# A change to a kernel

A Trainium2 kernel in raw Bass. Each change is traced through the code before it is run; then its result is given, and at the end why.

## The inputs

From the reference program:

~~~python
kernel_name = 'mk_vit_tower_d2_tok_img768_r4_fd49d6'
~~~

The reference program's inputs, by name, type and shape:

~~~text
x: float32 [8, 3, 64, 64]
L0_tok_W0: float32 [64, 48]
L0_tok_b0: float32 [64]
L0_tok_W1: float32 [64, 192]
L0_tok_b1: float32 [64]
L0_tok_W2: float32 [64, 768]
L0_tok_b2: float32 [64]
L0_tok_Wf: float32 [192, 192]
L0_tok_bf: float32 [192]
L0_tok_idx0: int32 [4096]
L0_tok_idx1: int32 [1024]
L0_tok_idx2: int32 [256]
L0_attn_w_in: float32 [576, 192]
L0_attn_w_out: float32 [192, 192]
L0_ffn_router_w: float32 [8, 192]
L0_ffn_w1: float32 [8, 192, 768]
L0_ffn_w2: float32 [8, 768, 192]
L1_attn_W_attn: float32 [192, 576]
L1_attn_b_attn: float32 [576]
L1_attn_P_q: float32 [192, 96]
L1_attn_P_k: float32 [192, 96]
L1_attn_P_v: float32 [192, 96]
L1_attn_W_back: float32 [96, 192]
L1_attn_W_proj: float32 [192, 192]
L1_attn_b_proj: float32 [192]
L1_ffn_Wr: float32 [8, 192]
L1_ffn_W1: float32 [8, 768, 192]
L1_ffn_b1: float32 [8, 768]
L1_ffn_W2: float32 [8, 192, 768]
L1_ffn_b2: float32 [8, 192]
L1_ffn_sW1: float32 [768, 192]
L1_ffn_sb1: float32 [768]
L1_ffn_sW2: float32 [192, 768]
L1_ffn_sb2: float32 [192]
~~~

## The kernel

This version passes the check below. Parts that the changes do not touch are left out, as marked.

~~~python
import concourse.bass as bass
import numpy as np
from concourse import mybir
from contextlib import ExitStack
F32 = mybir.dt.float32
BF16 = mybir.dt.bfloat16
F16 = mybir.dt.float16
I32 = mybir.dt.int32
U32 = mybir.dt.uint32
U8 = mybir.dt.uint8
ALU = mybir.AluOpType
ACT = mybir.ActivationFunctionType
AX = mybir.AxisListType
B, CH, IMG = 8, 3, 64
S, D = 256, 192
T = B * S
P = 128
NT = T // P
DC = D // 2
GP = 16
EMB = 64
H = 12
HD0 = D // H
DK = 96
HD1 = DK // H
E, FF = 8, 768
# ... lines 27 to 34 left out
    def __init__(self, eng, sem, turn=None, each=0):
        self.eng, self.sem, self.n, self.turn, self.each = eng, sem, 0, turn, each
# ... lines 37 to 42 left out
class Core:
    def __init__(self, nc, ctx):
        self.nc, self.ctx, self.sems, self.kept, self.done = nc, ctx, [], [], []
        self.h = self.sb("h", [P, NT, D], F32)
        self.ident = self.sb("ident", [P, P], F32)
# ... lines 48 to 50 left out
        self.scale = self.sb("scale", [P, 6], F32)
# ... lines 52 to 54 left out
    def sb(self, name, shape, dt=F32, ctx=None, side="left"):
        return (ctx or self.ctx).enter_context(self.nc.sbuf_tensor(name, shape, dt, side=side))
    def ps(self, name, shape, dt=F32, ctx=None):
        return (ctx or self.ctx).enter_context(self.nc.psum_tensor(name, shape, dt))
    def sem(self, name):
        self.sems.append(self.nc.alloc_semaphore(name))
        return self.sems[-1]
    def lasting(self, name):
        self.kept.append(self.nc.alloc_semaphore(name))
# ... lines 64 to 71 left out
    def reuse_semaphores(self, last=False):
# ... lines 73 to 77 left out
MATRICES = ("m0_w1", "m0_w2", "m1_w1", "m1_w2", "sh_w1", "sh_w2")
class Weigher:
    def __init__(self, c, a, tag, first, last, ctx, buffers=3, stage=None, places=None, pieces=None, early=0, shared=0):
        self.c, self.a, self.first, self.last = c, a, first, last
# ... lines 82 to 91 left out
        src = self.a[MATRICES[m]][e]
        rows, width = src.shape
        return self.places[self.place[n]][0:rows, 0:width], src, self.c.peaks[0:rows, m, e:e + 1]
    def load(self, sp, first=0, last=None):
# ... lines 96 to 104 left out
        src, _, out = self.piece(n)
        self.wait_staged(act, n)
        act.activation(src, src, ACT.Abs, accum_out=out).then_inc(self.weighed, 1)
    def weigh(self, dve, n):
        src, _, out = self.piece(n)
        self.wait_staged(dve, n)
        self.c.nc.vector.tensor_reduce(out, src, AX.X, ALU.max, apply_absolute_value=True)\
# ... lines 112 to 124 left out
        src, _, out = self.in_turn(i, q)
        dve.wait_ge(self.staged[q], i * 16 + 16)
        self.c.nc.vector.tensor_reduce(out, src, AX.X, ALU.max, apply_absolute_value=True)\
# ... lines 128 to 140 left out
        scale, unscale = self.c.scale[:, m], self.c.unscale[:, m]
# ... lines 142 to 146 left out
class Pieces:
    WIDTH = (2 * FF, FC * D)
    COUNT = 2 * E
# ... lines 150 to 163 left out
        self.high, self.low, self.framed, self.differed, self.lowered = (
            c.lasting(f"m0_{n}") for n in ("high", "low", "framed", "differed", "lowered"))
# ... lines 166 to 177 left out
        before = [m for m in range(n) if self.PLACE[m] == self.PLACE[n]]
# ... lines 179 to 183 left out
        ident = self.c.ident
# ... lines 185 to 188 left out
    def split_high(self, act, n):
        src, hi, lo, scale = self.piece(n)
        act.wait_ge(self.staged[self.PLACE[n]], 16 * self.PLACE[0:n + 1].count(self.PLACE[n]))
        act.activation(hi, src, ACT.Identity, scale=scale).then_inc(self.high, 1)
    def difference(self, pe, n, banks):
        src, hi, lo, scale = self.piece(n)
# ... lines 195 to 205 left out
        src, hi, lo, scale = self.piece(n)
# ... lines 207 to 209 left out
    def split_low(self, dve, n):
        src, hi, lo, scale = self.piece(n)
        dve.wait_ge(self.high, n + 1)
        self.c.nc.vector.scalar_tensor_tensor(lo, src, scale, hi, ALU.mult, ALU.subtract).then_inc(self.low, 1)
# ... lines 214 to 246 left out
def embed(c, a, scratch, out, proj, xnT, vf, views, scale_of, weigher):
    nc = c.nc
    XS = 4096.0
    EACH = 6
# ... lines 251 to 259 left out
        r0 = rest[:, T + pixels:T + pixels + 2 * B * EMB].rearrange("p (a b f) -> p a b f", a=2, b=B)
# ... lines 261 to 291 left out
        ordered, zeroed, cleared = c.sem("tok_ordered"), c.sem("tok_zeroed"), c.sem("tok_cleared")
        turned, kept, summed, shifted, planted, mixed, zkept, hkept, fused, measured = (
            c.sem(n) for n in ("tok_turned", "tok_kept", "tok_summed", "tok_shifted", "tok_planted", "tok_mixed",
                               "tok_zkept", "tok_hkept", "tok_fused", "tok_measured"))
        folded, wkept, sown, bkept, zset, crossed, widened, raised = (
            c.sem(f"tok_{n}") for n in ("folded", "wkept", "sown", "bkept", "zset", "crossed", "widened", "raised"))
        lower, upper = c.sem("tok_lower"), c.sem("tok_upper")
        chain = c.sem("tok_chain")
# ... lines 300 to 524 left out
                def take(i, m0, m1):
                    for m in range(m0, m1):
                        n = i * EACH + m
                        act.wait_ge(multiplied, n + 1)
                        if m < 4:
                            act.activation(qk_of(i, m), po[0:DC, n % 4, :].rearrange("p (b t) -> p b t", b=4), ACT.Copy,
                                           scale=1.0 / XS).then_inc(taken, 1)
                        else:
                            act.activation(v_of(i, m - 4), pair(po[:, n % 4]), ACT.Copy, scale=1.0 / XS)\
                               .then_inc(taken, 1)
# ... lines 535 to 752 left out
def attention0(c, a, scratch, out, proj, pieces, held):
# ... lines 754 to 756 left out
    with ExitStack() as s:
# ... lines 758 to 761 left out
        flat = room[:].rearrange("p b w -> p (b w)").bitcast(BF16)
# ... lines 763 to 771 left out
        with ExitStack() as s1:
# ... lines 773 to 800 left out
            NR, COUNT, LAST = 6, B * H * 2, 8
# ... lines 802 to 810 left out
            with ExitStack() as s2:
# ... lines 812 to 816 left out
                def score(pe, n, k, padded=None):
                    g, img = n % 3, k % B
                    if img < PADDED:
                        if img and padded:
                            pe.wait_ge(padded, 2 * img)
                        for qt in range(2):
                            for j in range(4):
                                r0, t0 = 32 * j, img * S
                                last = nc.tensor.matmul(pp[:, n % 2, j, qt * S:(qt + 1) * S],
                                                        pad[r0:r0 + HD0, g, t0 + qt * P:t0 + (qt + 1) * P],
                                                        pad[r0:r0 + HD0, 3 + g, t0:t0 + S], start=True, stop=True)
                        return last
                    load = k // B * LOADED + img - PADDED
                    if g == 0:
                        pe.wait_ge(loaded_heads[load % 2], 16 * (load // 2 + 1))
                    for j in range(4):
                        h = 4 * g + j
                        for qt in range(2):
                            last = nc.tensor.matmul(pp[:, n % 2, j, qt * S:(qt + 1) * S],
                                                    qkb[:, load % 2, h, qt * P:(qt + 1) * P],
                                                    qkb[:, load % 2, H + h, :], start=True, stop=True)
                    return last
                scored, read, chain, peaked, reduced, xrounded, lifted, padded, rounded, stored = (
                    c.sem(f"a0m_{n}") for n in ("scored", "read", "chain", "peaked", "reduced", "xrounded", "lifted",
                                                "padded", "rounded", "stored"))
                scored_again = c.sem("a0s_scored")
                with nc.Block(no_gpsimd_drain=True) as block:
# ... lines 844 to 872 left out
                    def _(act):
                        def pad_image(img):
                            t0 = img * S
# ... lines 876 to 883 left out
                        def round_image(img):
                            t0 = img * S
# ... lines 886 to 1041 left out
            with ExitStack() as s2:
# ... lines 1043 to 1046 left out
                vnow = c.sb("a0_vnow", [P, 2, 2, D], BF16, s2)
                copied = c.sem("a0c_copied")
                mxc = c.sb("a0_mxc", [P, B], F32, s2)
                pt = c.ps("a0_pt", [P, 3, 2, 2, S], F32, s2)
                pc = c.ps("a0_pc", [P, 2, 512], F32, s2)
                shifted = c.sem("a0c_shifted")
                raised, rounded, mixed = ([c.sem(f"a0c_{n}{j}") for j in range(3)]
                                          for n in ("raised", "rounded", "mixed"))
                taken = (c.sem("a0c_taken0"), c.sem("a0c_taken1"))
# ... lines 1056 to 1059 left out
                with nc.Block(no_gpsimd_drain=True) as block:
# ... lines 1061 to 1066 left out
                    def _(pe):
# ... lines 1068 to 1081 left out
                        def mix(i, n):
                            j, par = n % 3, n // 6
                            pe.wait_ge(rounded[j], i * 4 + n // 3 + 1)
                            if n % 6 == 0:
                                pe.wait_ge(copied, i * 2 + par + 1)
                                pe.wait_ge(taken[par], i)
                            for k in range(2):
                                h = 2 * (n % 6) + k
                                for qt in range(2):
                                    for kt in range(2):
                                        last = nc.tensor.matmul(
                                            pc[:, par, qt * D + h * HD0:qt * D + (h + 1) * HD0],
                                            at[:, j, k, kt, qt * P:(qt + 1) * P],
                                            vnow[:, par, kt, h * HD0:(h + 1) * HD0],
                                            start=(kt == 0), stop=(kt == 1))
                            last.then_inc(mixed[j], 1)
                        def turn(i, ahead):
                            for n in range(12):
                                if n + 3 < ahead:
                                    shift(i, n + 3)
                                mix(i, n)
# ... lines 1103 to 1115 left out
                    def _(act):
                        def turn(i):
                            for n in range(12):
                                j = n % 3
                                act.wait_ge(shifted, i * 12 + n + 1)
                                act.wait_ge(rounded[j], i * 4 + n // 3)
                                act.activation(e[:, j], pt[:, j], ACT.Exp, scale=col["s_s"]).then_inc(raised[j], 1)
# ... lines 1123 to 1126 left out
                    def _(dve):
                        v = nc.vector
                        def take(i, par):
                            for j in range(3):
                                dve.wait_ge(mixed[j], i * 4 + 2 * par + 2)
                            v.tensor_reduce(mxc[:, bass.ds(i * 2 + par, 1)], pc[:, par, 0:2 * D], AX.X, ALU.max,
                                            apply_absolute_value=True).then_inc(measured, 1)
                            v.tensor_copy(ctx0[:, bass.ds(i * 4 + 2 * par, 2), :],
                                          pc[:, par, 0:2 * D].rearrange("p (t d) -> p t d", t=2))\
                             .then_inc(taken[par], 1)
                        def fetch(i, par):
                            v.tensor_copy(vnow[:, par], vi[:, bass.ds(i * 4 + 2 * par, 2), :]).then_inc(copied, 1)
                        def turn(i, first=False, last=False):
                            for n in range(12):
                                j = n % 3
                                dve.wait_ge(raised[j], i * 4 + n // 3 + 1)
                                dve.wait_ge(mixed[j], i * 4 + n // 3)
                                v.tensor_scalar(at[:, j], e[:, j], MAGIC, MAGIC, ALU.add, ALU.subtract)\
                                 .then_inc(rounded[j], 1)
                                if n % 6 == 4:
                                    weigher.weigh_turn(dve, i, n // 6)
                                if n == 2 and not first:
                                    take(i - 1, 1)
                                    fetch(i, 1)
                                if n == 8:
                                    take(i, 0)
                                    if not last:
                                        fetch(i + 1, 0)
# ... lines 1155 to 1169 left out
            with ExitStack() as s2:
# ... lines 1171 to 1185 left out
                pb = c.ps("a0_pb", [P, 2, 1024], BF16, s2)
# ... lines 1187 to 1190 left out
                chain, peaked, reduced, rounded, turned, kept, taken, multiplied, ykept, scaled, lifted, summed, \
                    middled, squared, spread, rooted, inverted, raised, rdone, back, added, measured, warmed = (
# ... lines 1193 to 1197 left out
                with nc.Block(no_gpsimd_drain=True) as block:
# ... lines 1199 to 1208 left out
                    def _(pe):
                        def turn_context(g):
                            pe.wait_ge(rounded, g + 1)
                            if g >= 2:
                                pe.wait_ge(kept, g - 1)
                            for k in range(2):
                                for j in range(4):
                                    last = nc.tensor.transpose(
                                        pb[0:DC, g % 2, (4 * k + j) * P:(4 * k + j + 1) * P],
                                        ci[:, 4 * g + j, k * DC:(k + 1) * DC], c.identb[:])
                            last.then_inc(turned, 1)
# ... lines 1220 to 1389 left out
def experts(c, a, scratch, layer, total_d, prepared=None, following=None, back=None, pieces=None):
# ... lines 1391 to 1393 left out
    BIG, SMALL = 2 * T // (2 * P), E - 1
    MAXT = BIG + SMALL
    COLS = 2 * BIG + SMALL
# ... lines 1397 to 1399 left out
    NV, PARTS = 4, 3
    xn_d = scratch["xn"]
    W = 2 * FF
    with ExitStack() as s:
# ... lines 1404 to 1419 left out
        with ExitStack() as s1:
# ... lines 1421 to 1448 left out
            own = c.sb(f"{L}_own", [P, 2, MAXT], F32, s1)
# ... lines 1450 to 1510 left out
            with nc.Block(no_gpsimd_drain=True) as block:
# ... lines 1512 to 1707 left out
                def _(dve):
# ... lines 1709 to 1773 left out
                    def gates_of():
# ... lines 1775 to 1782 left out
                        flat = gates[:].rearrange("p k t -> p (k t)")
# ... lines 1784 to 1909 left out
        with ExitStack() as s1:
# ... lines 1911 to 1918 left out
            lowered, downed, stored = ((c.sem(f"{L}f_{n}0"), c.sem(f"{L}f_{n}1"))
# ... lines 1920 to 1922 left out
            pq = pu[:, MAXT % 2]
# ... lines 1924 to 2148 left out
class Shared:
# ... lines 2150 to 2171 left out
        self.py = c.ps("sh_py", [P, 2, 512], F32, ctx)
# ... lines 2173 to 2192 left out
    def prepare(self, pool, router):
# ... lines 2194 to 2207 left out
        bias, mine, own, scale = self.bb[:, 0:D], self.bb[:, D:D + 1], self.bb[:, D + 1:D + 2], self.bb[:, D + 2:]
# ... lines 2209 to 2215 left out
    def weights_high(self, act, i):
        src, dst, scale = self.matrices[i]
        act.wait_ge(self.loaded[i], 16)
        act.activation(dst[:, 0, :], src, ACT.Identity, scale=scale).then_inc(self.whigh, 1)
    def weights_low(self, dve, i):
        src, dst, scale = self.matrices[i]
# ... lines 2222 to 2263 left out
    def high(self, act, m):
# ... lines 2265 to 2282 left out
class Halves:
    WIDTH = (2 * FF, FC * D)
    COUNT, FRONT, RAW, PARTS = 2 * E, 7, 4, 3
# ... lines 2286 to 2291 left out
        self.highs, self.scaled, self.lowered = (c.sem(f"hv_{n}") for n in ("highs", "scaled", "lowered"))
# ... lines 2293 to 2303 left out
    def high(self, act, n):
        raw, parts, scale = self.tiles(n)
# ... lines 2306 to 2310 left out
        raw, parts, scale = self.tiles(n)
        act.wait_ge(self.highs, n + 1)
        act.activation(raw, raw, ACT.Identity, scale=scale).then_inc(self.scaled, 1)
    def low(self, pool, n):
        raw, parts, scale = self.tiles(n)
# ... lines 2316 to 2323 left out
class Folded:
    PARTS = 3
# ... lines 2326 to 2340 left out
        self.wscale, self.wunscale, self.vscale, self.sscale = (wsc[:, i:i + 1] for i in range(4))
    COUNT = 16 * 7
# ... lines 2343 to 2353 left out
    def copies(self, part, m):
        rows = DC + m
        src = self.wc1[0:rows, part, m, 0:2 * DK].rearrange("p (h d) -> p h d", h=2 * H)
# ... lines 2357 to 2375 left out
    def high(self, act, pq):
        act.wait_ge(self.folded, 3)
        act.activation(self.wo[0:DK, :], pq[0:DK, 2, 0:D], ACT.Copy).then_inc(self.wfolded, 1)
# ... lines 2379 to 2382 left out
        act.wait_ge(self.cleared, 1)
        for m in range(2):
            act.wait_ge(self.whigh, m + 1)
            act.activation(self.triple(0, m), self.copies(0, m), ACT.Copy).then_inc(self.copied, 1)
        act.wait_ge(self.wfolded, 1)
        act.wait_ge(self.copied, 4)
# ... lines 2389 to 2392 left out
    def low(self, dve, pq):
# ... lines 2394 to 2402 left out
        v.tensor_reduce(self.top[:, 2:3], self.top[:, 0:2], AX.X, ALU.max).then_inc(self.wpeaked, 1)
# ... lines 2404 to 2407 left out
        v.reciprocal(wscale, wunscale).then_inc(self.wscaled, 1)
        dve.wait_ge(self.wscaled, 1)
        v.tensor_scalar(self.vscale, wunscale, 1.0 / 4096.0, None, ALU.mult)
        v.tensor_scalar(self.sscale, wunscale, wunscale, 2.0 ** 20 / float(HD1) ** 0.5, ALU.mult, ALU.mult)
        link(v.tensor_scalar(self.mask[:], self.mask[:], wscale, wscale, ALU.mult, ALU.mult))
        for m in range(2):
            dve.wait_ge(self.whigh, m + 1)
            v.scalar_tensor_tensor(self.wc1[0:DC + m, 1, m, :], pq[0:DC + m, m, 0:3 * DK], wscale[0:DC + m],
                                   self.wc1[0:DC + m, 0, m, :], ALU.mult, ALU.subtract).then_inc(self.wlow, 1)
        dve.wait_ge(self.cleared, 1)
        for m in range(2):
            dve.wait_ge(self.wlow, m + 1)
            v.tensor_copy(self.triple(1, m), self.copies(1, m)).then_inc(self.copied, 1)
        dve.wait_ge(self.copied, 4)
def attention1(c, a, scratch, weights, back):
# ... lines 2423 to 2439 stand in the diff
            with ExitStack() as s2:
                st = c.sb("a1_st", [P, NT, 6], F32, s2)
                mv = c.sb("a1_mv", [P, NT, 2], F32, s2)
                sd = c.sb("a1_sd", [P, NT], F32, s2)
                rs = c.sb("a1_rs", [P, NT], F32, s2)
                xn = c.sb("a1_xn", [P, NT, D], F32, s2)
                xs = c.sb("a1_xs", [DC + 1, 2, 2, T], F16, s2)
                him = c.sb("a1_him", [P, 3, 512], F16, s2)
                pt = c.ps("a1_pt", [P, 4, 512], F32, s2)
                pq = c.ps("a1_pq", [P, 4, 512], F32, s2)
                (cleared, spread, rooted, normed, turned, xhigh, xlow, multiplied, masked, kept, vkept, chain) = (
# ... lines 2451 to 2454 left out
                EACH = 2 * GROUPS + 1
# ... lines 2456 to 2459 left out
                with nc.Block(no_gpsimd_drain=True) as block:
                    @block.sync
                    def _(sp):
                        for n in range(4):
                            halves.fetch(sp, n)
                        weigher.load(sp)
                        for n in range(Halves.FRONT - 1):
                            halves.store(sp, n)
                            halves.fetch(sp, n + 4)
                    @block.gpsimd
                    def _(pool):
# ... lines 2471 to 2478 stand in the diff
                    @block.tensor
                    def _(pe):
                        def turn_rows(g):
                            pe.wait_ge(normed, 2 * g + 2)
                            if g >= 4:
                                pe.wait_ge(xlow, g - 3)
                            for k in range(2):
                                for j in range(2):
                                    last = nc.tensor.transpose(
                                        pt[0:DC, g % 4, k * S + j * P:k * S + (j + 1) * P],
                                        xn[:, 2 * g + j, k * DC:(k + 1) * DC], c.ident[:])
                            last.then_inc(turned, 1)
                        def project(i, z0=0, z1=EACH):
                            pe.wait_ge(xlow, 2 * i + 2)
                            for z in range(z0, z1):
                                n = i * EACH + z
                                if n >= 4:
                                    if is_v(n - 4):
                                        pe.wait_ge(vkept, (n - 4) // EACH + 1)
                                    else:
                                        pe.wait_ge(kept, scores_before(n - 4) + 1)
# ... lines 2500 to 2522 left out
                        pe.wait_ge(cleared, 2)
# ... lines 2524 to 2535 left out
                    def _(act):
# ... lines 2537 to 2540 left out
                        def x_high(g):
                            act.wait_ge(turned, g + 1)
# ... lines 2543 to 2545 left out
                        def take(i, z0=0, z1=EACH):
                            for z in range(z0, z1):
                                n = i * EACH + z
                                act.wait_ge(multiplied, n + 1)
                                if z < 2 * GROUPS:
                                    r, u = z // GROUPS, scores_before(n)
                                    if u >= 3:
                                        act.wait_ge(kept, u - 2)
                                    act.activation(him[:, u % 3, :], pq[:, n % 4, :], ACT.Identity,
                                                   bias=rowc[:, 2 + r:3 + r], scale=rowc[:, r:r + 1])\
                                       .then_inc(masked, 1)
                                    if z % 3 == 2 and 2 * i + z // 3 < Halves.FRONT:
                                        halves.scale(act, 2 * i + z // 3)
# ... lines 2559 to 2567 stand in the diff
                        root(1)
                        take(0, 0, 2)
                        root(2)
                        take(0, 2, 4)
                        root(3)
                        for g in range(2, 4):
                            x_high(g)
                        take(0, 4)
                        for g in range(4, 6):
                            x_high(g)
                        take(1)
# ... lines 2579 to 2582 left out
                        act.wait_ge(vkept, 4)
                    @block.vector
                    def _(dve):
# ... lines 2586 to 2598 left out
                        def norm(q):
                            dve.wait_ge(rooted, q + 1)
                            link(v.reciprocal(rs[:, 4 * q:4 * q + 4], sd[:, 4 * q:4 * q + 4]))
                            for t in range(4 * q, 4 * q + 4):
                                v.tensor_scalar(xn[:, t, :], c.h[:, t, :], mv[:, t, 0:1], rs[:, t:t + 1],
                                                ALU.subtract, ALU.mult).then_inc(normed, 1)
# ... lines 2605 to 2610 left out
                        def take(i, z0=0, z1=2 * GROUPS):
                            for z in range(z0, z1):
                                n = i * EACH + z
                                r, g, u = z // GROUPS, z % GROUPS, scores_before(n)
                                dve.wait_ge(masked, u + 1)
                                v.scalar_tensor_tensor((qs, ks)[r][:, g, i * 512:(i + 1) * 512], pq[:, n % 4, :],
                                                       DOWN, him[:, u % 3, :], ALU.mult, ALU.subtract)\
                                 .then_inc(kept, 1)
# ... lines 2619 to 2644 left out
                        dve.wait_ge(kept, 8 * GROUPS)
            with ExitStack() as s2:
# ... lines 2647 to 2650 left out
                LATE = 5
                SPANS = ((0, LATE), (LATE, B))
                sent = (c.sem("a1r_sent0"), c.sem("a1r_sent1"))
                moved = c.sem("a1r_moved")
                def put_rows(sp, part):
                    t0, t1 = (img * S for img in SPANS[part])
                    sp.dma_start(rows_d[:, t0:t1], rows[:, t0:t1]).then_inc(moved, 16)
                def take_rows(sp, part):
                    t0, t1 = (img * S for img in SPANS[part])
                    sp.wait_ge(moved, 16 * (part + 1))
                    for j in range(4):
                        n = j * PARTS * GROUPS
                        sp.dma_start(qs[32 * j + KS:32 * j + KS + PARTS, :, t0:t1],
                                     rows_d[n:n + PARTS * GROUPS, t0:t1].rearrange("(r g) t -> r g t", r=PARTS))\
                          .then_inc(sent[part], 16)
                def diagonal(bank):
                    return bank.rearrange("p (x c) -> p x c", c=S)[:, :, 0:P]
                def both(major):
# ... lines 2669 to 2677 stand in the diff
                    def bank(part):
                        img0, img1 = SPANS[part]
                        return pa[0:PARTS * H, HOMES[part]].rearrange("r a b -> r (a b)").bitcast(F16)[
                            :, 0:(img1 - img0) * S]
                    with nc.Block(no_gpsimd_drain=True) as block:
                        def split_maxima(eng, g, link, part):
# ... lines 2684 to 2691 left out
                            for r in range(2):
                                link(g.tensor_copy(third(r), top))
                                link(g.tensor_tensor(top, top, third(r), ALU.subtract))
                            g.tensor_copy(third(2), top).then_inc(split, 1)
                        @block.sync
                        def _(sp):
                            for n in range(Halves.FRONT - 1, Halves.COUNT):
                                halves.store(sp, n)
                                halves.fetch(sp, n + 4)
                                if n == Halves.COUNT - 4:
                                    sp.wait_ge(kept, 1)
                                    put_rows(sp, 0)
                                if n == Halves.COUNT - 3:
# ... lines 2705 to 2736 stand in the diff
                        @block.tensor
                        def _(pe):
                            def score(n):
                                j, img, g = n % 2, n // GROUPS, n % GROUPS
                                pe.wait_ge(read[j], n // 2)
                                if n == LAST[0] + 5:
                                    pe.wait_ge(kept, 1)
                                for qt in range(2):
                                    for hh in range(4):
                                        r0, at0 = 32 * hh, img * S
                                        nc.tensor.matmul(pa[:, j, hh, qt * P:(1 + 2 * qt) * P],
                                                         qs[r0:r0 + KS, g, at0 + qt * P:at0 + (qt + 1) * P],
                                                         ks[r0:r0 + KS, g, at0:at0 + P * (qt + 1)],
                                                         start=(qt == 0), stop=False)
                                for hh in range(4):
                                    last = nc.tensor.matmul(diagonal(pa[:, j, hh]), c.identb[:], both(0),
                                                            start=False, stop=True)
                                last.then_inc(scored, 1)
                            def turn_maxima(part):
                                img0, img1 = SPANS[part]
                                pe.wait_ge(split, part + 1)
# ... lines 2758 to 2763 left out
                                last.then_inc(turned, 1)
# ... lines 2765 to 2770 left out
                        def _(dve):
                            v = nc.vector
                            link = Chain(dve, chain).link
                            def maxima(n):
                                j, img, g = n % 2, n // GROUPS, n % GROUPS
                                dve.wait_ge(scored, n + 1)
                                for qt in range(2):
                                    last = v.tensor_reduce(
                                        neg[:, img, qt, 4 * g:4 * g + 4], pa[:, j, :, qt * P:(1 + 2 * qt) * P],
                                        AX.X, ALU.max, negate=True)
                                last.then_inc(read[j], 1)
                            def keep_maxima(part):
                                t0, t1 = (img * S for img in SPANS[part])
                                dve.wait_ge(turned, part + 1)
                                v.tensor_copy(rows[:, t0:t1], bank(part)).then_inc(kept, 1)
                            for n in range(GROUPS * B):
                                maxima(n)
                            dve.wait_ge(split, 1)
                            split_maxima(dve, v, link, 1)
# ... lines 2790 to 2808 stand in the diff
                        put_rows(sp, 1)
# ... lines 2810 to 2823 stand in the diff
                                                     qs[r0:r0 + KS + PARTS, g, at0 + kt * P:at0 + S],
                                                     start=(kt == 0), stop=False)
                            for hh in range(HG):
# ... lines 2827 to 2926 stand in the diff
            py = c.ps("a1_py", [P, 4, 512], F32, s1)
            turned, kept, multiplied, added, oneset, measured = (
                c.sem(f"a1o_{n}") for n in ("turned", "kept", "multiplied", "added", "oneset", "measured"))
            c.retire()
            with nc.Block(no_gpsimd_drain=True) as block:
                @block.tensor
                def _(pe):
                    for g in range(4):
                        for j in range(4):
                            t = 4 * g + j
                            last = nc.tensor.transpose(pt[0:DK, g, j * P:(j + 1) * P],
                                                       cx[:, t].rearrange("p h d -> p (h d)"), c.ident[:])
                        last.then_inc(turned, 1)
                    pe.wait_ge(oneset, 1)
                    for t in range(NT):
                        pe.wait_ge(kept, t // 4 + 1)
# ... lines 2943 to 2947 left out
                def _(act):
                    for g in range(4):
                        act.wait_ge(turned, g + 1)
                        act.activation(cT[0:DK, g * 512:(g + 1) * 512], pt[0:DK, g, :], ACT.Copy).then_inc(kept, 1)
                @block.vector
                def _(dve):
                    nc.vector.memset(cT[DK:DK + 1, :], 1.0).then_inc(oneset, 1)
# ... lines 2955 to 2965 left out
def program(nc, a, out, scratch):
    with ExitStack() as ctx:
        c = Core(nc, ctx)
        split = ExitStack()
# ... lines 2970 to 2982 left out
        c.reuse_semaphores(last=True)
def interpolation(n_in, n_out):
# ... lines 2985 to 2987 left out
    high = np.minimum(low + 1, n_in - 1)
# ... lines 2989 to 3078 left out
~~~

## The check

Each version is built for the chip and then run in the instruction-level simulator with its race detector on. The run must end, and the outputs must be finite and agree with the reference within bounds. A version can fail by a data race, a semaphore race, a deadlock, NaN or inf, wrong values, a read of memory that it has not written, or a refusal by the build. The simulator fills memory that was never written with NaN and refuses most reads of bytes that still belong to an earlier tile. The race detector takes semaphore waits and drains, with what follows from them, as order. Queue order serves between TensorE's matmuls and transposes, except in the row-tile case below; on another engine it does not order a compute instruction's write after an earlier compute instruction's read, whatever the distance. It also counts as data races, when nothing orders them, two engines on one PSUM bank and 32-partition quadrant, reads included; two matmuls from different row tiles of one tiling mode into one bank and quadrant; and two Pool instructions in which different Q7 cores both read or both write the same 16 partitions, the cores being counted from each operand's start partition. A wait on an engine's compute instruction covers its earlier compute instructions. Most reads of SBUF or PSUM bytes last written under another tensor's name are refused, padding included.

## Change 1, to the kernel above

~~~diff
--- before.py
+++ after.py
@@ -2423,17 +2423,23 @@
     nc = c.nc
     PARTS = 3
     KS = PARTS * HD1
-    VW = PARTS * HD1 + 1
+    VW = HD1 + 1
+    COLS = 4 * 32
     XS, DOWN, ROW = 4096.0, 2.0 ** -22, float(2 ** 15)
     PRODUCTS = ((0, 0), (0, 1), (1, 0))
     GROUPS = H // 4
     wo, rowc, mask, wch, wc1 = weights.wo, weights.rowc, weights.mask, weights.wch, weights.wc1
     vscale, sscale = weights.vscale, weights.sscale
     with ExitStack() as s:
-        vv = c.sb("a1_vv", [P, NT, H, HD1], F32, s)
-        vp = c.sb("a1_vp", [P, NT, H, VW], BF16, s)
+        vv = c.sb("a1_vv", [P, NT, GROUPS * (COLS + VW)], F32, s)
         cx = c.sb("a1_cx", [P, NT, H, HD1], F32, s)
         halves = Halves(c, a, scratch, s)
+        def columns_of(t, h):
+            first = h // 4 * COLS + h % 4 * 32
+            return vv[:, t, first:first + 32]
+        def own(t0, t1, d0, d1):
+            return vv[:, t0:t1, :].rearrange("p t (u x) -> p t u x", u=GROUPS)[:, :, :, 0:COLS]\
+                .rearrange("p t u (j x) -> p t u j x", j=4)[:, :, :, :, d0:d1]
         with ExitStack() as s1:
             qs = c.sb("a1_qs", [P, GROUPS, T], F16, s1)
             ks = c.sb("a1_ks", [P, GROUPS, T], F16, s1)
@@ -2471,8 +2477,11 @@
                         pool.memset(xs[DC:DC + 1, 0, 1, :], XS).then_inc(cleared, 1)
                         pool.memset(xs[DC:DC + 1, 1, 1, :], 0.0).then_inc(cleared, 1)
                         pool.wait_ge(cleared, 2)
-                        pool.memset(vp[:, :, :, VW - 1:VW], 1.0).then_inc(cleared, 1)
+                        pool.memset(vv[:], 0.0).then_inc(cleared, 1)
                         pool.wait_ge(cleared, 3)
+                        for u in range(GROUPS):
+                            pool.memset(own(0, NT, HD1, VW)[:, :, u], 1.0).then_inc(cleared, 1)
+                        pool.wait_ge(cleared, 3 + GROUPS)
                         for n in range(Halves.FRONT - 1):
                             halves.low(pool, n)
                         weigher.reduce(pool)
@@ -2559,9 +2568,12 @@
                                     elif z % 3 == 0 and 2 * i + z // 3 < Halves.FRONT:
                                         halves.high(act, 2 * i + z // 3)
                                 else:
-                                    act.activation(vv[:, 4 * i:4 * i + 4],
-                                                   pq[:, n % 4, 0:4 * DK].rearrange("p (t h d) -> p t h d", t=4, h=H),
-                                                   ACT.Identity, scale=vscale).then_inc(vkept, 1)
+                                    act.wait_ge(cleared, 3)
+                                    src = pq[:, n % 4, 0:4 * DK].rearrange("p (t u j d) -> p t u j d", t=4, u=GROUPS, j=4)
+                                    for u in range(GROUPS):
+                                        last = act.activation(own(4 * i, 4 * i + 4, 0, HD1)[:, :, u], src[:, :, u],
+                                                              ACT.Identity, scale=vscale)
+                                    last.then_inc(vkept, 1)
                         root(0)
                         for g in range(2):
                             x_high(g)
@@ -2669,9 +2681,8 @@
                     return mask[:, major:major + 1, :].to_broadcast([P, 2, P])
                 with ExitStack() as s3:
                     pa = c.ps("a1_pa", [P, 2, 4, 512], F32, s3)
-                    scored, chain, split, turned, kept, cast, less, pchain, warm = (
-                        c.sem(f"a1m_{n}") for n in ("scored", "chain", "split", "turned", "kept", "cast", "less",
-                                                    "pchain", "warm"))
+                    scored, chain, split, turned, kept, pchain, warm = (
+                        c.sem(f"a1m_{n}") for n in ("scored", "chain", "split", "turned", "kept", "pchain", "warm"))
                     read = (c.sem("a1m_read0"), c.sem("a1m_read1"))
                     LAST = [GROUPS * img1 - 1 for _, img1 in SPANS]
                     HOMES = (1 - LAST[0] % 2, 0)
@@ -2705,32 +2716,20 @@
                                     take_rows(sp, 0)
                         @block.scalar
                         def _(act):
-                            def cast_v(r):
-                                act.wait_ge(less, r)
-                                act.activation(vp[:, :, :, r * HD1:(r + 1) * HD1], vv[:], ACT.Copy).then_inc(cast, 1)
                             for n in range(Halves.FRONT, Halves.COUNT):
-                                if n - Halves.FRONT < PARTS:
-                                    cast_v(n - Halves.FRONT)
                                 halves.high(act, n)
                                 halves.scale(act, n)
                                 if n == Halves.COUNT - 4:
                                     t0, t1 = (img * S for img in SPANS[0])
                                     act.wait_ge(turned, 1)
                                     act.activation(rows[:, t0:t1], bank(0), ACT.Copy).then_inc(kept, 1)
-                            act.wait_ge(cast, PARTS)
                             act.wait_ge(kept, 2)
                             act.activation(parts[0:1, 0, 0, 0, 0, 0:1], neg[0:1, 0, 0, 0:1], ACT.Exp)\
                                .then_inc(warm, 1)
                             act.wait_ge(warm, 1)
                         @block.gpsimd
                         def _(pool):
-                            def less_v(r):
-                                pool.wait_ge(cast, r + 1)
-                                nc.gpsimd.tensor_tensor(vv[:], vv[:], vp[:, :, :, r * HD1:(r + 1) * HD1], ALU.subtract)\
-                                  .then_inc(less, 1)
                             for n in range(Halves.FRONT - 1, Halves.COUNT):
-                                if 0 < n - Halves.FRONT + 1 < PARTS:
-                                    less_v(n - Halves.FRONT)
                                 if n == Halves.COUNT - 5:
                                     split_maxima(pool, nc.gpsimd, Chain(pool, pchain).link, 0)
                                 halves.low(pool, n)
@@ -2790,19 +2789,15 @@
                             keep_maxima(1)
                             dve.wait_ge(kept, 2)
                 HG = 3
-                LIFT = float(2 ** 15)
+                UNITS = H // HG
                 e = c.sb("a1_e", [P, 4, HG, 3 * P], F32, s2)
-                hl = c.sb("a1_hl", [P, 4, 2, HG, 3 * P], F16, s2)
-                vnow = c.sb("a1_vnow", [P, 2, 2, H, VW], BF16, s2)
-                copied = c.sem("a1c_copied")
-                vsum = c.sb("a1_vsum", [P, 2, 12, HD1], F32, s2)
-                inv = c.sb("a1_inv", [P, 2, 12], F32, s2)
+                flat = c.sb("a1_flat", [P, 2, S], F32, s2)
+                inv = c.sb("a1_inv", [P, 2, 2, 4, GROUPS], F32, s2)
                 pb = c.ps("a1_pb", [P, 2, HG, 512], F32, s2)
-                pc = c.ps("a1_pc", [P, 2, 512], F32, s2)
-                scored, summed, inverted = (c.sem(f"a1c_{n}") for n in ("scored", "summed", "inverted"))
-                raised, taken, high = ((c.sem(f"a1c_{n}0"), c.sem(f"a1c_{n}1")) for n in ("raised", "taken", "high"))
-                mixed, lowered = ([c.sem(f"a1c_{n}{b}") for b in range(4)] for n in ("mixed", "lowered"))
-                turns = B // 2
+                pc = c.ps("a1_pc", [P, 2, 2, S], F32, s2)
+                scored, mixed, copied, turned, inverted, taken = (
+                    c.sem(f"a1c_{n}") for n in ("scored", "mixed", "copied", "turned", "inverted", "taken"))
+                raised = (c.sem("a1c_raised0"), c.sem("a1c_raised1"))
                 with nc.Block(no_gpsimd_drain=True) as block:
                     @block.sync
                     def _(sp):
@@ -2810,14 +2805,15 @@
                         take_rows(sp, 1)
                     @block.tensor
                     def _(pe):
-                        def score(i, n):
-                            j, at0 = n % 2, i * 2 * S + (n // 4) * S
-                            if n % 4 == 0 and 2 * i + n // 4 in (0, LATE):
-                                pe.wait_ge(sent[0 if i == 0 else 1], 16 * 4)
-                            pe.wait_ge(raised[j], i * 4 + n // 2)
+                        def score(n):
+                            j, img = n % 2, n // UNITS
+                            at0 = img * S
+                            if n % UNITS == 0 and img in (0, LATE):
+                                pe.wait_ge(sent[0 if img == 0 else 1], 16 * 4)
+                            pe.wait_ge(raised[j], n // 2)
                             for kt in range(2):
                                 for hh in range(HG):
-                                    h = HG * (n % 4) + hh
+                                    h = HG * (n % UNITS) + hh
                                     r0, g = 32 * (h % 4), h // 4
                                     nc.tensor.matmul(pb[:, j, hh, 2 * kt * P:(2 + kt) * P],
                                                      ks[r0:r0 + KS + PARTS, g, at0 + kt * P:at0 + (kt + 1) * P],
@@ -2827,100 +2823,67 @@
                                 last = nc.tensor.matmul(diagonal(pb[:, j, hh]), c.identb[:], both(1),
                                                         start=False, stop=True)
                             last.then_inc(scored, 1)
-                        def mix(i, n):
-                            pe.wait_ge(lowered[n % 4], i * 2 + n // 4 + 1)
-                            if n % 4 == 0:
-                                pe.wait_ge(copied, i * 2 + n // 4 + 1)
-                            if n % 2 == 0:
-                                pe.wait_ge(taken[n // 2 % 2], i * 2 + n // 4)
-                            for hh in range(HG):
-                                h = HG * (n % 4) + hh
-                                for qt in range(2):
-                                    first = (qt * 6 + h % 6) * VW
-                                    for kt in range(qt + 1):
-                                        blk = qt if kt == 0 else 2
-                                        for r in range(2):
-                                            last = nc.tensor.matmul(
-                                                pc[:, n // 2 % 2, first:first + VW],
-                                                hl[:, n % 4, r, hh, blk * P:(blk + 1) * P],
-                                                vnow[:, n // 4, kt, h, :],
-                                                start=(kt == 0 and r == 0), stop=(kt == qt and r == 1))
-                            last.then_inc(mixed[n % 4], 1)
-                        def turn(i, ahead):
-                            for n in range(8):
-                                if n + 2 < ahead:
-                                    score(i, n + 2)
-                                if n >= 1:
-                                    mix(i, n - 1)
-                                elif i >= 1:
-                                    mix(i - 1, 7)
-                        score(0, 0)
-                        score(0, 1)
-                        for i in range(turns - 1):
-                            turn(i, 10)
-                        turn(turns - 1, 8)
-                        mix(turns - 1, 7)
+                        def mix(n):
+                            img = n // UNITS
+                            pe.wait_ge(raised[n % 2], n // 2 + 1)
+                            if n % UNITS == 0 and img >= 2:
+                                pe.wait_ge(copied, img - 1)
+                            for kt in range(2):
+                                for hh in range(HG):
+                                    h = HG * (n % UNITS) + hh
+                                    r0 = 32 * (h % 4)
+                                    last = nc.tensor.matmul(pc[r0:r0 + 32, img % 2, 0, kt * P:S],
+                                                            columns_of(2 * img + kt, h),
+                                                            e[:, n % 4, hh, 2 * kt * P:(2 + kt) * P],
+                                                            start=(kt == 0 and h < 4), stop=(kt == 1 and h >= H - 4))
+                            last.then_inc(mixed, 1)
+                        def turn_context(img):
+                            pe.wait_ge(copied, img + 1)
+                            if img >= 2:
+                                pe.wait_ge(taken, 2 * (img - 1))
+                            for t in range(2):
+                                last = nc.tensor.transpose(pc[:, img % 2, 1, t * P:(t + 1) * P],
+                                                           flat[:, img % 2, t * P:(t + 1) * P], c.ident[:])
+                            last.then_inc(turned, 1)
+                        score(0)
+                        score(1)
+                        for n in range(UNITS * B):
+                            if n + 2 < UNITS * B:
+                                score(n + 2)
+                            mix(n)
+                            if n % UNITS == 0 and n > 0:
+                                turn_context(n // UNITS - 1)
+                        turn_context(B - 1)
                     @block.scalar
                     def _(act):
-                        def turn(i):
-                            for n in range(8):
-                                j = n % 2
-                                act.wait_ge(scored, i * 8 + n + 1)
-                                act.wait_ge(lowered[n % 4], i * 2 + n // 4)
-                                act.activation(e[:, n % 4], pb[:, j, :, 0:3 * P], ACT.Exp, scale=sscale).then_inc(raised[j], 1)
-                                if n % 4:
-                                    act.wait_ge(raised[j], i * 4 + n // 2 + 1)
-                                    act.wait_ge(mixed[n % 4], i * 2 + n // 4)
-                                    act.activation(hl[:, n % 4, 0], e[:, n % 4], ACT.Copy, scale=LIFT)\
-                                       .then_inc(high[1], 1)
-                        turn(0)
-                        for i in range(1, turns):
-                            turn(i)
+                        scale = act.alloc_register("a1_scale")
+                        act.reg_load(scale, sscale[0:1, :].bitcast(I32))
+                        for n in range(UNITS * B):
+                            act.wait_ge(scored, n + 1)
+                            if n >= 4:
+                                act.wait_ge(mixed, n - 3)
+                            act.activation(e[:, n % 4], pb[:, n % 2, :, 0:3 * P], ACT.Exp, scale=scale)\
+                               .then_inc(raised[n % 2], 1)
                     @block.vector
                     def _(dve):
                         v = nc.vector
-                        def split_high(i, n):
-                            dve.wait_ge(raised[0], i * 4 + n // 2 + 1)
-                            dve.wait_ge(mixed[n % 4], i * 2 + n // 4)
-                            v.tensor_scalar(hl[:, n % 4, 0], e[:, n % 4], LIFT, None, ALU.mult).then_inc(high[0], 1)
-                        def split_low(i, n):
-                            if n % 4:
-                                dve.wait_ge(high[1], i * 6 + 3 * (n // 4) + n % 4)
-                            else:
-                                dve.wait_ge(high[0], i * 2 + n // 4 + 1)
-                            v.scalar_tensor_tensor(hl[:, n % 4, 1], e[:, n % 4], LIFT, hl[:, n % 4, 0],
-                                                   ALU.mult, ALU.subtract).then_inc(lowered[n % 4], 1)
-                        def take(i, m):
-                            j = m % 2
-                            for b in range(2):
-                                dve.wait_ge(mixed[2 * j + b], i * 2 + m // 2 + 1)
-                            src = pc[:, j, 0:12 * VW].rearrange("p (t d) -> p t d", t=12)
-                            v.tensor_reduce(vsum[:, j],
-                                            src[:, :, 0:VW - 1].rearrange("p t (r d) -> p t d r", r=PARTS),
-                                            AX.X, ALU.add).then_inc(summed, 1)
-                            v.reciprocal(inv[:, j], src[:, :, VW - 1]).then_inc(inverted, 1)
-                            dve.wait_ge(summed, i * 4 + m + 1)
-                            dve.wait_ge(inverted, i * 4 + m + 1)
-                            out = cx[:, bass.ds(i * 4 + 2 * (m // 2), 2), 6 * j:6 * j + 6, :]
-                            v.tensor_tensor(out, vsum[:, j].rearrange("p (t h) d -> p t h d", t=2),
-                                            inv[:, j].rearrange("p (t h) -> p t h", t=2).unsqueeze(3)
-                                            .to_broadcast([P, 2, 6, HD1]), ALU.mult).then_inc(taken[j], 1)
-                        def turn(i):
-                            for img in range(2):
-                                v.tensor_copy(vnow[:, img], vp[:, bass.ds(i * 4 + 2 * img, 2), :, :])\
-                                 .then_inc(copied, 1)
-                            for n in range(8):
-                                if n % 4 == 0:
-                                    split_high(i, n)
-                                split_low(i, n)
-                                if n % 2 == 1 and n > 2:
-                                    take(i, n // 2 - 1)
-                            take(i, 3)
-                        turn(0)
-                        for i in range(1, turns):
-                            turn(i)
-                        dve.wait_ge(taken[0], 2 * turns)
-                        dve.wait_ge(taken[1], 2 * turns)
+                        for img in range(B):
+                            j = img % 2
+                            dve.wait_ge(mixed, UNITS * (img + 1))
+                            v.tensor_copy(flat[:, j, :], pc[:, j, 0, :]).then_inc(copied, 1)
+                            dve.wait_ge(turned, img + 1)
+                            rows_of = pc[:, j, 1, :].rearrange("p (t j x) -> p t j x", t=2, j=4)[:, :, :, 0:GROUPS * VW]\
+                                .rearrange("p t j (u d) -> p t j u d", u=GROUPS)
+                            for t in range(2):
+                                last = v.reciprocal(inv[:, j, t], rows_of[:, t, :, :, HD1])
+                            last.then_inc(inverted, 1)
+                            dve.wait_ge(inverted, img + 1)
+                            for t in range(2):
+                                v.tensor_tensor(cx[:, 2 * img + t].rearrange("p (u j) d -> p j u d", j=4),
+                                                rows_of[:, t, :, :, 0:HD1],
+                                                inv[:, j, t].unsqueeze(3).to_broadcast([P, 4, GROUPS, HD1]),
+                                                ALU.mult).then_inc(taken, 1)
+                        dve.wait_ge(taken, 2 * B)
         with ExitStack() as s1:
             cT = c.sb("a1_cT", [DK + 1, T], F32, s1)
             pt = c.ps("a1_ptt", [P, 4, 512], F32, s1)
~~~

### Trace

1. Hunks in order.
- H1: `VW` goes from 25 to 9; `COLS` = 128; `vv` becomes [P, 16, 3·(128+9) = 411] F32; `vp` is removed; views `columns_of` and `own` are added.
- H2: Pool zeroes all of `vv`, then writes three memsets of ones; `cleared` runs to 6.
- H3: ScalarE writes V through `own` in three activations, after `cleared` ≥ 3; `vkept` is incremented on the last.
- H4–H5: `cast`, `less`, `cast_v`, `less_v` are removed.
- H6: `hl`, `vnow`, `vsum` go; `flat` is new; `pc` becomes [P, 2, 2, 256] F32; new semaphores.
- H7: `score` is re-indexed by n = 0..31.
- H8: new `mix`, `turn_context`, an Exp with a register scale, a new VectorE loop.

2. Layout of `vv`. HD1 = 8, GROUPS = 3. `own` splits 411 into three blocks of 137 and keeps the first 128, so head h = 4u+j lies at 137u + 32j + 0..7, its one at +8. `columns_of` starts at 128g + 32j, with g = h//4. Is the stride mismatch, 128 against 137, a fault? The head's data relative to its window starts at 137g − 128g = 9g: offsets 0..8, 9..17, 18..26, all under 32. Does a neighbour intrude? Window g=1, j=0 covers 128..159; the last data of u=0 ends at 104, head 4 is at 137..145, the next at 169. Window g=2, j=0 covers 256..287; u=1, j=3 is 233..241, head 8 is 274..282. Window h=11 covers 352..383, data 370..378, inside 411. Each window holds one head and zeros, which is what `rows_of` assumes with `0:GROUPS * VW` split as (u d).

3. Writers of `vv`. `pool.memset(vv[:], 0.0)` covers every byte under the name `vv`. `pool.wait_ge(cleared, 3)` precedes the ones, and `act.wait_ge(cleared, 3)` precedes the V writes. Can 3 be met by other increments? The Pool waits for 2 before the third increment and for 3 before the next ones, so 2 and 3 each have one meaning. The ones (offset 8) and V (offsets 0..7) are disjoint bytes. The three ones memsets use all 128 partitions from partition 0, so every core keeps its own 16. `pool.wait_ge(cleared, 3 + GROUPS)` and `act.wait_ge(vkept, 4)` finish both writers inside the block. `last.then_inc(vkept, 1)` covers the two earlier activations, so the PE's reuse of `pq` stays guarded.

4. Removed blocks. `cast` and `less` ordered only `vp` and `vv`, which that block no longer touches. `kept`, `warm` and the `halves` calls keep their waits. Space: `vv` grows from 6,144 to 26,304 bytes, while `vp` (9,600) goes, a net 10,560 in the first two blocks; the total cannot be formed from the printed lines. In the third block `hl` (18,432) also goes. PSUM: `pb` six banks, `pc` 2×2 KiB, eight in all.

5. `score(n)` writes `pb[:, n%2]` after `raised[j] ≥ n//2`: n=2 needs Exp 0, n=17 needs 8 (Exp 1..15), n=31 needs 15. Within one `score`, each hh has its own bank, so row tiles do not share one. `sent[1]` is awaited at n=20, img 5. Exp n waits `scored ≥ n+1` and `mixed ≥ n−3`, the mix that last read `e[:, n%4]`. Closed.

6. Accumulation in `mix`. Bank img%2, quadrant h%4, columns 0:256 (kt=0, `e` 0:256) and 128:256 (kt=1, `e` 256:384). n=0: heads 0,1,2 start quadrants 0,1,2. n=1: head 3 starts quadrant 3, heads 4,5 add into 0,1. n=2: heads 6,7,8 add; n=3: heads 9,10,11 add. The Trainium skill, PSUM — Partial Sum Buffer, states that a first matmul clears bits only in the quadrants it writes, so the start at n=1 leaves quadrants 0..2 alone. Each quadrant gets one start that covers all 256 columns. Other heads add zeros to a head's rows. All use 128 rows, one row tile.

7. Both halves of `pc[:, j]` share a bank: does anything collide? PE order: mix(4) , turn_context(0), mix(5..8), turn_context(1). Bank 0 accesses: mix 0..3, copy 0 (waits `mixed ≥ 4`), transposes 0 (wait `copied ≥ 1`), reciprocals and products of img 0 (wait `turned ≥ 1`), then mix(8). The transposes clear bank 0's bits after img 0 is complete, and mix(8), mix(9) restart it.

8. What orders mix(8) after VectorE's reads of `pc[:, 0, 1]`? It waits `copied ≥ img − 1` = 1, which is copy 0 only, and copy 0 precedes those reads. Earlier PE waits: turn_context(0) has `copied ≥ 1`; turn_context(1), with `copied ≥ 2`, comes after mix(8) in the loop (`mix(n)` then `turn_context(n // UNITS - 1)`). `taken` is awaited only in turn_context(img ≥ 2), first at n=12. Through ScalarE: mix(8) waits `raised[0] ≥ 5`, and Exp waits only `scored` and `mixed`, both from the PE; no VectorE wait exists in that loop. So the TensorE write to bank 0, quadrants 0..2, columns 0:256, is unordered against the reciprocals and `tensor_tensor` reads of bank 0, columns 256:512, on all quadrants. Different columns do not help: the check counts bank and quadrant. mix(9..11) follow `copied ≥ 2`, which covers those reads; mix(8) does not. The same gap recurs at mix(12) (`copied ≥ 2`, against img 1's reads in bank 1) through mix(28).

9. Remaining VectorE orders. Copy 2 rewrites `flat[:, 0]` after `turned ≥ 2`, which covers transposes 0. `inv[:, 0]` is rewritten at img 2: `turned ≥ 3` follows `pe.wait_ge(taken, 2)`, which covers the reads. No cycle: copy 1 needs mix(7), issued before turn_context(1); turn_context(7) needs `taken ≥ 12`, reached at img 5. `taken` ends at 16.

10. Operands. `mix` now multiplies F32 by F32, 32 columns of weights, output at partitions 0/32/64/96; both dtypes match. The product has one PSUM input and three free dims after the partition. `inv` and `cx` are F32. `scale=scale` passes a register loaded from partition 0 of `sscale`; the Trainium skill, ScalarE: Activation LUTs, names immediates and per-partition pointers as the forms of scale, and the Trainium skill does not say how a register is treated. The dedicated `reg_load` with an I32 view leaves a refusal possible, not shown. Whether `sscale` is equal on all partitions is decided in lines left out.

11. Ranking. A build refusal (register scale, or 10 KiB more SBUF) would come first, but neither follows from the printed lines. The bank conflict of step 8 is missing an order on every schedule and first appears at mix(8) against img 0's reads of `pc[:, 0, 1, :]`. Layout, accumulation and counts closed. The forecast is a data race on PSUM bank 0 of `pc`.

Verdict before the run: it fails with a data race (chance of passing: 7 in 100).

### Result

The version failed with a data race.

~~~text
PsumBankConflict: PSUM bank conflict (core 0): PE WRITE(a1_pc) and the earlier DVE READ(a1_pc) both use PSUM bank 6, partitions 0-31, and nothing orders them: the earlier instruction is DVE instruction #928 and engine PE is only synchronized with DVE instructions through #924.
Prior Instruction I-9442 : DVE TensorTensor out=[dt.float32@a1_cx_set+96:[[1536, 128], [8, 4], [32, 3], [1, 8]]] in=[dt.float32@a1_pc_set+384:[[1024, 128], [32, 4], [9, 3], [1, 8]], dt.float32@a1_inv_set+12:[[48, 128], [1, 12], [0, 8]]] op=AluOpType.mult  update:S[a1c_taken]++1
Current Instruction I-8928 :  PE Matmult wait:S[a1c_copied]>=1 out=[dt.float32@a1_pc_set:[[1024, 32], [1, 256]]] in=[dt.float32@a1_e_set:[[4608, 128], [1, 256]], dt.float32@a1_vv_set+1644:[[6576, 128], [1, 32]]] start_tensor_calc=True stop_tensor_calc=False tile_size=(128, 32) tile_position=(0, 0) 
~~~

## Trying a fix

Step 8 found this. I-8928 is mix(8)'s first matmul; I-9442, DVE #928, is image 0's second product (a1_cx+96, a1_pc+384), four instructions past copy 0, #924. The start of each later image must wait for the bank's last products, so `taken` replaces `copied`.

~~~diff
--- before.py
+++ after.py
@@ -2828,5 +2828,5 @@
                             pe.wait_ge(raised[n % 2], n // 2 + 1)
                             if n % UNITS == 0 and img >= 2:
-                                pe.wait_ge(copied, img - 1)
+                                pe.wait_ge(taken, 2 * (img - 1))
                             for kt in range(2):
                                 for hh in range(HG):
~~~

Each image adds two to `taken`, so 2 * (img - 1) covers all VectorE reads through image img - 2, its copy included, at mix(8) to mix(28). No cycle arises: turn_context(img - 2) is issued after mix(4 * (img - 1)), before this wait. The build and image 0's steps already ran. What remains is a wrong value, for instance if `sscale` differed between partitions, or a later fault that the stop hid; both look unlikely. Chance of passing: 88 in 100.

The patched version passed the check.

The run confirms the forecast: the order closes, no second fault shows, and the values agree; the patched version was not run on a chip. The patch cures the fault with a real order. It gives up the overlap of an image's first `mix` with VectorE's products two images earlier. The `taken` wait in `turn_context` is now redundant. Another cure would issue `turn_context(img - 1)` before `mix(4 * img)`: its `copied` wait also covers those reads.

## Why change 1 failed

The rule comes from the check and from the Trainium skill, PSUM — Partial Sum Buffer: two engines on one bank and quadrant collide even at disjoint columns, with an error status and wrong reads. A chip would be harmed whenever the accesses overlap. Before the change, `pe.wait_ge(taken[n // 2 % 2], i * 2 + n // 4)` in `mix` protected the bank.

The trace in hindsight. Step 8 decided it, and it holds, its place for the first PE wait on `taken` included.

The build accepted the register `scale=scale`, the larger `vv` and the F32 matmuls, which settles what steps 4, 10 and 11 left open about a refusal. The patched version keeps the layout of step 2, the accumulation of step 6 and that scale, and its outputs agree with the reference in the simulator. Steps 4 and 10, and the try's view that a wrong value was unlikely, rested in part on left-out lines. The trace named no second fault, and none appeared.

To carry over. When a rewrite packs two buffers into one PSUM bank, the waits before an engine uses either half must cover every earlier access, read or write, by another engine to that bank and quadrant, not only those to the half in use.
